# Filler matmuls that keep the TensorEngine busy during the first image's body, written into the next tile's PSUM bank

A Trainium2 kernel in raw Bass, reviewed for correctness before it was run.

## The reference

~~~python
import numpy as np
import jax
import jax.numpy as jnp
def _softmax(x, axis=-1):
    return jax.nn.softmax(x, axis=axis)
def _gelu(x):
    return jax.nn.gelu(x, approximate=True)
def _silu(x):
    return jax.nn.silu(x)
def _sigmoid(x):
    return jax.nn.sigmoid(x)
def _layernorm(x, axis=-1, eps=1e-05):
    m = jnp.mean(x, axis=axis, keepdims=True)
    v = jnp.var(x, axis=axis, keepdims=True)
    return (x - m) / jnp.sqrt(v + eps)
def _scatter_add(tgt, idx, src, axis=0):
    return tgt.at[idx].add(src)
def _segment_sum(src, seg, n):
    return jax.ops.segment_sum(src, seg, n)
kernel_name = 'mk_conv_attn_hybrid_d2_conv_nchw512_r2_1d8b85'
def setup_inputs(seed: int=0):
    np.random.seed(seed)
    _w = jnp.asarray
    def _rec_inputs():
        import jax
        import jax.numpy as jnp
        _gk = jax.random.key(seed)
        x = -0.0002928 + 1 * jax.random.normal(jax.random.fold_in(_gk, 1), (8, 256, 32, 32), jnp.float32)
        return x
    x = _rec_inputs()
    def _L0_conv_setup():
        import jax, jax.numpy as jnp
        import numpy as np
        import math
        N_GROUPS = 32
        N_HEADS = 8
        EPS = 1e-05
        def _group_norm(x, w, b):
            B, C, L = x.shape
            xg = x.reshape(B, N_GROUPS, C // N_GROUPS, L)
            mean = jnp.mean(xg, axis=(2, 3), keepdims=True)
            var = jnp.var(xg, axis=(2, 3), keepdims=True)
            xn = ((xg - mean) * jax.lax.rsqrt(var + EPS)).reshape(B, C, L)
            return xn * w[None, :, None] + b[None, :, None]
        key = jax.random.key(seed)
        ks = jax.random.split(key, 6)
        B, C, Hs, Ws = (8, 256, 32, 32)
        x = jax.random.normal(ks[0], (B, C, Hs, Ws), dtype=jnp.float32)
        gn_w = jnp.ones((C,), dtype=jnp.float32)
        gn_b = jnp.zeros((C,), dtype=jnp.float32)
        w_qkv = jax.random.normal(ks[1], (3 * C, C), dtype=jnp.float32) * 0.02
        b_qkv = jax.random.normal(ks[2], (3 * C,), dtype=jnp.float32) * 0.02
        w_proj = jax.random.normal(ks[3], (C, C), dtype=jnp.float32) * 0.02
        b_proj = jax.random.normal(ks[4], (C,), dtype=jnp.float32) * 0.02
        return {'x': x, 'gn_w': gn_w, 'gn_b': gn_b, 'w_qkv': w_qkv, 'b_qkv': b_qkv, 'w_proj': w_proj, 'b_proj': b_proj}
    _L0_conv_all = _L0_conv_setup()
    _L0_conv_in = {k: v for k, v in _L0_conv_all.items() if k in ('gn_w', 'gn_b', 'w_qkv', 'b_qkv', 'w_proj', 'b_proj')}
    del _L0_conv_all
    def _L1_attn_setup():
        import jax, jax.numpy as jnp
        import numpy as np
        B, N, C, H = (128, 100, 256, 8)
        D = C // H
        BASE = 10000.0
        def _rope(x):
            d = x.shape[-1]
            inv_freq = 1.0 / BASE ** (jnp.arange(0, d, 2, dtype=jnp.float32) / d)
            t = jnp.arange(x.shape[1], dtype=jnp.float32)
            freqs = jnp.outer(t, inv_freq)
            emb = jnp.concatenate([freqs, freqs], axis=-1)
            cos = jnp.cos(emb)[None, :, None, :]
            sin = jnp.sin(emb)[None, :, None, :]
            x1, x2 = (x[..., :d // 2], x[..., d // 2:])
            return x * cos + jnp.concatenate([-x2, x1], axis=-1) * sin
        key = jax.random.key(seed)
        k0, k1, k2 = jax.random.split(key, 3)
        x = jax.random.normal(k0, (B, N, C), jnp.float32)
        Wqk = jax.random.normal(k1, (C, 2 * C), jnp.float32) * C ** (-0.5)
        bqk = jnp.zeros((2 * C,), jnp.float32)
        lepe_w = jax.random.normal(k2, (C, 1, 3), jnp.float32) * 0.3
        lepe_b = jnp.zeros((C,), jnp.float32)
        return {'x': x, 'Wqk': Wqk, 'bqk': bqk, 'lepe_w': lepe_w, 'lepe_b': lepe_b}
    _L1_attn_all = _L1_attn_setup()
    _L1_attn_in = {k: v for k, v in _L1_attn_all.items() if k in ('Wqk', 'bqk', 'lepe_w', 'lepe_b')}
    del _L1_attn_all
    def _L1_ffn_setup():
        import jax, jax.numpy as jnp
        import numpy as np
        def _haar_dwt2(x):
            a = x[:, ::2, ::2]
            b = x[:, ::2, 1::2]
            c = x[:, 1::2, ::2]
            d = x[:, 1::2, 1::2]
            ll = (a + b + c + d) * 0.5
            lh = (a + b - c - d) * 0.5
            hl = (a - b + c - d) * 0.5
            hh = (a - b - c + d) * 0.5
            return (ll, lh, hl, hh)
        def _haar_idwt2(ll, lh, hl, hh):
            a = (ll + lh + hl + hh) * 0.5
            b = (ll + lh - hl - hh) * 0.5
            c = (ll - lh + hl - hh) * 0.5
            d = (ll - lh - hl + hh) * 0.5
            B, H2, W2 = ll.shape
            out = jnp.zeros((B, 2 * H2, 2 * W2), ll.dtype)
            out = out.at[:, ::2, ::2].set(a)
            out = out.at[:, ::2, 1::2].set(b)
            out = out.at[:, 1::2, ::2].set(c)
            out = out.at[:, 1::2, 1::2].set(d)
            return out
        def _interp_linear_last(x, m):
            n = x.shape[-1]
            pos = jnp.linspace(0.0, 1.0, m, dtype=x.dtype) * (n - 1)
            i0 = jnp.clip(jnp.floor(pos).astype(jnp.int32), 0, n - 2)
            w = pos - i0.astype(x.dtype)
            return x[..., i0] * (1.0 - w) + x[..., i0 + 1] * w
        key = jax.random.key(seed)
        k0, k1, k2 = jax.random.split(key, 3)
        b, f, c, hidden = (64, 128, 256, 1024)
        x = jax.random.normal(k0, (b, f, c), dtype=jnp.float32)
        fc1_w = jax.random.normal(k1, (hidden, c), dtype=jnp.float32) * 0.02
        fc1_b = jnp.zeros((hidden,), dtype=jnp.float32)
        fc2_w = jax.random.normal(k2, (c // 2, hidden), dtype=jnp.float32) * 0.02
        fc2_b = jnp.zeros((c // 2,), dtype=jnp.float32)
        return {'x': x, 'fc1_w': fc1_w, 'fc1_b': fc1_b, 'fc2_w': fc2_w, 'fc2_b': fc2_b}
    _L1_ffn_all = _L1_ffn_setup()
    _L1_ffn_in = {k: v for k, v in _L1_ffn_all.items() if k in ('fc1_w', 'fc1_b', 'fc2_w', 'fc2_b')}
    del _L1_ffn_all
    return {'x': x, 'L0_conv_gn_w': _L0_conv_in['gn_w'], 'L0_conv_gn_b': _L0_conv_in['gn_b'], 'L0_conv_w_qkv': _L0_conv_in['w_qkv'], 'L0_conv_b_qkv': _L0_conv_in['b_qkv'], 'L0_conv_w_proj': _L0_conv_in['w_proj'], 'L0_conv_b_proj': _L0_conv_in['b_proj'], 'L1_attn_Wqk': _L1_attn_in['Wqk'], 'L1_attn_bqk': _L1_attn_in['bqk'], 'L1_attn_lepe_w': _L1_attn_in['lepe_w'], 'L1_attn_lepe_b': _L1_attn_in['lepe_b'], 'L1_ffn_fc1_w': _L1_ffn_in['fc1_w'], 'L1_ffn_fc1_b': _L1_ffn_in['fc1_b'], 'L1_ffn_fc2_w': _L1_ffn_in['fc2_w'], 'L1_ffn_fc2_b': _L1_ffn_in['fc2_b']}
def reference(x, L0_conv_gn_w, L0_conv_gn_b, L0_conv_w_qkv, L0_conv_b_qkv, L0_conv_w_proj, L0_conv_b_proj, L1_attn_Wqk, L1_attn_bqk, L1_attn_lepe_w, L1_attn_lepe_b, L1_ffn_fc1_w, L1_ffn_fc1_b, L1_ffn_fc2_w, L1_ffn_fc2_b):
    import jax
    import jax.numpy as jnp
    def _L0_conv_ref(x, gn_w, gn_b, w_qkv, b_qkv, w_proj, b_proj):
        import jax, jax.numpy as jnp
        import numpy as np
        import math
        N_GROUPS = 32
        N_HEADS = 8
        EPS = 1e-05
        def _group_norm(x, w, b):
            B, C, L = x.shape
            xg = x.reshape(B, N_GROUPS, C // N_GROUPS, L)
            mean = jnp.mean(xg, axis=(2, 3), keepdims=True)
            var = jnp.var(xg, axis=(2, 3), keepdims=True)
            xn = ((xg - mean) * jax.lax.rsqrt(var + EPS)).reshape(B, C, L)
            return xn * w[None, :, None] + b[None, :, None]
        B, C, Hs, Ws = x.shape
        L = Hs * Ws
        xf = x.reshape(B, C, L)
        xn = _group_norm(xf, gn_w, gn_b)
        qkv = jnp.einsum('oc,bcl->bol', w_qkv, xn) + b_qkv[None, :, None]
        ch = C // N_HEADS
        qkv = qkv.reshape(B * N_HEADS, 3 * ch, L)
        q, k, v = (qkv[:, :ch], qkv[:, ch:2 * ch], qkv[:, 2 * ch:])
        scale = 1.0 / math.sqrt(math.sqrt(ch))
        weight = jnp.einsum('bct,bcs->bts', q * scale, k * scale)
        weight = jax.nn.softmax(weight.astype(jnp.float32), axis=1).astype(weight.dtype)
        a = jnp.einsum('bts,bcs->bct', weight, v)
        a = a.reshape(B, C, L)
        h = jnp.einsum('oc,bcl->bol', w_proj, a) + b_proj[None, :, None]
        return (xf + h).reshape(B, C, Hs, Ws)
    def _L1_attn_ref(x, Wqk, bqk, lepe_w, lepe_b):
        import jax, jax.numpy as jnp
        import numpy as np
        B, N, C, H = (128, 100, 256, 8)
        D = C // H
        BASE = 10000.0
        def _rope(x):
            d = x.shape[-1]
            inv_freq = 1.0 / BASE ** (jnp.arange(0, d, 2, dtype=jnp.float32) / d)
            t = jnp.arange(x.shape[1], dtype=jnp.float32)
            freqs = jnp.outer(t, inv_freq)
            emb = jnp.concatenate([freqs, freqs], axis=-1)
            cos = jnp.cos(emb)[None, :, None, :]
            sin = jnp.sin(emb)[None, :, None, :]
            x1, x2 = (x[..., :d // 2], x[..., d // 2:])
            return x * cos + jnp.concatenate([-x2, x1], axis=-1) * sin
        b, n, c = x.shape
        h, d = (H, C // H)
        qk = x @ Wqk + bqk
        q = jax.nn.elu(qk[..., :c]) + 1.0
        k = jax.nn.elu(qk[..., c:]) + 1.0
        qh = q.reshape(b, n, h, d)
        kh = k.reshape(b, n, h, d)
        vh = x.reshape(b, n, h, d)
        q_r = _rope(qh).transpose(0, 2, 1, 3)
        k_r = _rope(kh).transpose(0, 2, 1, 3)
        qh = qh.transpose(0, 2, 1, 3)
        kh = kh.transpose(0, 2, 1, 3)
        vh = vh.transpose(0, 2, 1, 3)
        kmean = kh.mean(axis=2)
        z = 1.0 / (jnp.einsum('bhnd,bhd->bhn', qh, kmean) + 1e-06)
        scale = n ** (-0.5)
        kv = jnp.einsum('bhnd,bhne->bhde', k_r * scale, vh * scale)
        out = jnp.einsum('bhnd,bhde->bhne', q_r, kv) * z[..., None]
        out = out.transpose(0, 2, 1, 3).reshape(b, n, c)
        v_ncw = x.transpose(0, 2, 1)
        lepe = jax.lax.conv_general_dilated(v_ncw, lepe_w, window_strides=(1,), padding=[(1, 1)], feature_group_count=c, dimension_numbers=('NCH', 'OIH', 'NCH'))
        lepe = lepe + lepe_b[None, :, None]
        return out + lepe.transpose(0, 2, 1)
    def _L1_ffn_ref(x, fc1_w, fc1_b, fc2_w, fc2_b):
        import jax, jax.numpy as jnp
        import numpy as np
        def _haar_dwt2(x):
            a = x[:, ::2, ::2]
            b = x[:, ::2, 1::2]
            c = x[:, 1::2, ::2]
            d = x[:, 1::2, 1::2]
            ll = (a + b + c + d) * 0.5
            lh = (a + b - c - d) * 0.5
            hl = (a - b + c - d) * 0.5
            hh = (a - b - c + d) * 0.5
            return (ll, lh, hl, hh)
        def _haar_idwt2(ll, lh, hl, hh):
            a = (ll + lh + hl + hh) * 0.5
            b = (ll + lh - hl - hh) * 0.5
            c = (ll - lh + hl - hh) * 0.5
            d = (ll - lh - hl + hh) * 0.5
            B, H2, W2 = ll.shape
            out = jnp.zeros((B, 2 * H2, 2 * W2), ll.dtype)
            out = out.at[:, ::2, ::2].set(a)
            out = out.at[:, ::2, 1::2].set(b)
            out = out.at[:, 1::2, ::2].set(c)
            out = out.at[:, 1::2, 1::2].set(d)
            return out
        def _interp_linear_last(x, m):
            n = x.shape[-1]
            pos = jnp.linspace(0.0, 1.0, m, dtype=x.dtype) * (n - 1)
            i0 = jnp.clip(jnp.floor(pos).astype(jnp.int32), 0, n - 2)
            w = pos - i0.astype(x.dtype)
            return x[..., i0] * (1.0 - w) + x[..., i0 + 1] * w
        b, f, c = x.shape
        ll, lh, hl, hh = _haar_dwt2(x)
        ll_up = _interp_linear_last(ll, c)
        h = jax.nn.gelu(jnp.einsum('bfc,hc->bfh', ll_up, fc1_w) + fc1_b, approximate=False)
        ll_new = jnp.einsum('bfh,oh->bfo', h, fc2_w) + fc2_b
        return _haar_idwt2(ll_new, lh, hl, hh)
    def _gn(v, G=32, eps=1e-05):
        B_, C_, H_, W_ = v.shape
        g = v.reshape(B_, G, C_ // G, H_, W_)
        m = jnp.mean(g, axis=(2, 3, 4), keepdims=True)
        s = jnp.var(g, axis=(2, 3, 4), keepdims=True)
        return ((g - m) / jnp.sqrt(s + eps)).reshape(v.shape)
    def _ln_c(v, eps=1e-06):
        m = jnp.mean(v, axis=1, keepdims=True)
        s = jnp.var(v, axis=1, keepdims=True)
        return (v - m) / jnp.sqrt(s + eps)
    def _ln_t(v, eps=1e-05):
        m = jnp.mean(v, axis=-1, keepdims=True)
        s = jnp.var(v, axis=-1, keepdims=True)
        return (v - m) / jnp.sqrt(s + eps)
    def _to_tokens(v):
        B_, C_, H_, W_ = v.shape
        return v.reshape(B_, C_, H_ * W_).transpose(0, 2, 1)
    def _from_tokens(t, like):
        B_, C_, H_, W_ = like.shape
        return t.transpose(0, 2, 1).reshape(B_, C_, H_, W_)
    x = _L0_conv_ref(x, L0_conv_gn_w, L0_conv_gn_b, L0_conv_w_qkv, L0_conv_b_qkv, L0_conv_w_proj, L0_conv_b_proj)
    t = _to_tokens(x)
    t = t + _L1_attn_ref(_ln_t(t), L1_attn_Wqk, L1_attn_bqk, L1_attn_lepe_w, L1_attn_lepe_b)
    t = t + _L1_ffn_ref(_ln_t(t), L1_ffn_fc1_w, L1_ffn_fc1_b, L1_ffn_fc2_w, L1_ffn_fc2_b)
    x = _from_tokens(t, x)
    return x
_drawn_inputs = setup_inputs
def setup_inputs(seed=0):
    import zlib
    import numpy as np
    out = dict(_drawn_inputs(seed))
    spreads = {'L0_conv_gn_w': (1.0, 0.6),
     'L0_conv_gn_b': (0.0, 0.652),
     'L1_attn_bqk': (0.0, 2.0),
     'L1_attn_lepe_b': (0.0, 0.305),
     'L1_ffn_fc1_b': (0.0, 0.8),
     'L1_ffn_fc2_b': (0.0, 0.289)}
    factors = {'L0_conv_w_qkv': 4.471,
     'L0_conv_b_qkv': 7.305,
     'L0_conv_w_proj': 3.935,
     'L1_attn_Wqk': 28.754,
     'L0_conv_b_proj': 8.0,
     'L1_ffn_fc1_w': 4.923}
    for name, (base, spread) in spreads.items():
        noise = np.random.default_rng([zlib.crc32(name.encode()), seed]).standard_normal(out[name].shape)
        drawn = base * np.exp(spread * noise) if base else spread * noise
        out[name] = jnp.asarray(drawn.astype(out[name].dtype))
    for name, factor in factors.items():
        out[name] = (out[name] * factor).astype(out[name].dtype)
    return out
~~~

## The kernel before

This version passed the check below.

Parts that the change does not touch are left out, as marked.

~~~python
from contextlib import ExitStack
import numpy as np
import concourse.bass as bass
from concourse import mybir
F32 = mybir.dt.float32
F32R = mybir.dt.float32r
ALU = mybir.AluOpType
ACT = mybir.ActivationFunctionType
AX_X = mybir.AxisListType.X
P = 128
B, C, L = 8, 256, 1024
NC = C // P
NG = 2
HG, D = 4, 32
NB = L // P
HALF = 512
HID = 1024
LL = C // 2
GN_SIZE = 8
UNITS = NG * NB * HG
PHASE = NB * HG
DMA = 16
CONSTS = {}
_at = 0
for _name, _width in (("gn_mean", P), ("minus_half", 4), ("eps", 2), ("ident", P), ("head_mask", P),
                      ("head_mean", HG), ("pair_rows", P // 2), ("interp", NC * LL),
                      ("cos_tok", NB * D), ("sin_tok", NB * D),
                      ("cos_ch", L), ("sin_ch", L)):
    CONSTS[_name] = (_at, _at + _width)
    _at += _width
CONST_W = _at
EARLY = CONSTS["ident"][0]
PARAMS = {}
_at = 0
for _name, _width in (("bq", 2), ("bk", 2), ("bproj", 2), ("bqk", 4), ("lepe_w", 6), ("lepe_bias", 6),
                      ("b1", 8), ("b2", 1), ("gn_w", 2), ("gn_b", 2), ("bv", C)):
    PARAMS[_name] = (_at, _at + _width)
    _at += _width
PARAM_W = _at
PE_FIRST = {
    "w1": (25, 27), "pq1": (11, 12), "pv1": (0, 0), "pk1": (19, 20), "gn": (39,), "pq0": (43, 44),
    "pk0": (49, 56), "pv0": (45, 56), "values": (6, 10, 14, 18, 22, 26, 30, 34, 38, 42, 46, 50, 54, 58, 62),
}
ACT_FIRST = {
    "copy": (35, 36), "pq1": (12, 13), "pk1": (20, 20), "apply": (41, 42), "pq0": (43, 44), "pk0": (50, 55),
}
DVE_FIRST = {
    "invert": (4, 8, 12, 16, 20, 24, 28, 32, 36, 40, 44, 48, 52, 56, 60), "w1": (27, 29), "pv1": (1, 3),
    "pq1": (13, 14), "pk1": (21, 21), "stats": (28, 33, 34, 37), "moments": (38,), "gn": (40,), "pq0": (44, 45),
    "pk0": (51, 57), "pv0": (47, 63),
}
POOL_FIRST = {
    "scale": (5, 9, 13, 17, 21, 25, 29, 33, 37, 41, 45, 49, 53, 57, 61), "load": (23,), "squares": (38,),
    "affine": (42,),
}
PE_STEADY = {
    "proj": (4, 5, 7, 8), "x1T": (9, 9, 10, 13), "lnT": (15, 15, 16, 16), "qk": (17, 18, 21, 22, 24, 25, 28, 29),
    "kT": (23, 26, 30, 31), "kv": (28, 33), "den": (31,), "denT": (32,), "out": (35, 37, 40, 41),
    "uT": (39, 39, 41, 42), "rT": (47, 50, 51, 51), "ll": (48,), "fc1": (48, 48, 49, 49, 49, 49, 49, 49),
    "fc2": (52, 53, 55, 56), "pq1": (11, 12), "pv1": (0, 0), "pk1": (19, 20), "gn": (39,), "pq0": (43, 44),
    "pk0": (49, 56), "pv0": (45, 56), "values": (2, 6, 10, 14, 18, 22, 26, 30, 34, 38, 42, 46, 50, 54, 58, 62),
}
ACT_STEADY = {
    "copy": (3, 4, 35, 36), "x1T": (9, 10, 11, 14), "lnT": (15, 15, 16, 16),
    "qk": (18, 18, 21, 22, 24, 25, 28, 30), "den": (31,), "rT": (47, 51, 51, 51), "ll": (48,),
    "fc1": (49, 49, 49, 49, 49, 49, 49, 49), "pq1": (12, 13), "pk1": (20, 20), "apply": (41, 42), "pq0": (43, 44),
    "pk0": (50, 55),
}
DVE_STEADY = {
    "invert": (0, 4, 8, 12, 16, 20, 24, 28, 32, 36, 40, 44, 48, 52, 56, 60), "norm1": (11, 14, 15, 16),
    "norm2": (42, 45, 46, 47), "proj": (5, 6, 9, 9), "x1T": (10, 11, 12, 15),
    "qk": (18, 19, 22, 23, 25, 27, 29, 31), "kT": (24, 27, 31, 32), "kv": (30, 35), "denT": (33,),
    "out": (37, 39, 41, 41), "uT": (40, 40, 42, 43), "fc2": (57,), "up": (61, 63), "pv1": (1, 3), "pq1": (13, 14),
    "pk1": (21, 21), "stats": (28, 33, 34, 37), "moments": (38,), "gn": (40,), "pq0": (44, 45), "pk0": (51, 57),
    "pv0": (47, 63),
}
POOL_STEADY = {
    "scale": (1, 5, 9, 13, 17, 21, 25, 29, 33, 37, 41, 45, 49, 53, 57, 61), "rsqrt1": (12, 12, 13, 15),
    "rsqrt2": (39, 42, 44, 45), "kmean": (32,), "lepe": (15, 19, 21, 21, 21, 23, 24, 24, 24, 25, 25, 26),
    "turn": (28, 32, 34, 35, 36, 36), "pairs": (43, 45, 46, 46), "load": (23,), "squares": (38,), "affine": (42,),
}
PE_LAST = {
    "proj": (4, 5, 7, 8), "x1T": (9, 9, 10, 13), "lnT": (15, 15, 16, 16), "qk": (17, 18, 21, 22, 24, 25, 28, 29),
    "kT": (23, 26, 30, 31), "kv": (28, 33), "den": (31,), "denT": (32,), "out": (35, 37, 40, 41),
    "uT": (39, 39, 41, 42), "rT": (47, 50, 51, 51), "ll": (48,), "fc1": (48, 48, 49, 49, 49, 49, 49, 49),
    "fc2": (52, 53, 55, 56), "pq1": (11, 12), "pv1": (0, 0), "pk1": (19, 20),
    "values": (2, 6, 10, 14, 18, 22, 26, 30, 34, 38, 42, 46, 50, 54, 58, 62),
}
ACT_LAST = {
# ... lines 90 to 93 left out
DVE_LAST = {
    "invert": (0, 4, 8, 12, 16, 20, 24, 28, 32, 36, 40, 44, 48, 52, 56, 60), "norm1": (11, 14, 15, 16),
    "norm2": (42, 45, 46, 47), "proj": (5, 6, 9, 9), "x1T": (10, 11, 12, 15),
    "qk": (18, 19, 22, 23, 25, 27, 29, 31), "kT": (24, 27, 31, 32), "kv": (30, 35), "denT": (33,),
    "out": (37, 39, 41, 41), "uT": (40, 40, 42, 43), "fc2": (57,), "up": (61, 63), "pv1": (1, 3), "pq1": (13, 14),
    "pk1": (21, 21),
}
POOL_LAST = {
    "scale": (1, 5, 9, 13, 17, 21, 25, 29, 33, 37, 41, 45, 49, 53, 57, 61), "rsqrt1": (12, 12, 13, 15),
    "rsqrt2": (39, 42, 44, 45), "kmean": (32,), "lepe": (15, 19, 21, 21, 21, 23, 24, 24, 24, 25, 25, 26),
    "turn": (28, 32, 34, 35, 36, 36), "pairs": (43, 45, 46, 46),
}
PE_TAIL = {
    "proj": (0, 0, 2, 3), "x1T": (2, 3, 5, 5), "lnT": (5, 8, 14, 17), "qk": (20, 21, 23, 23, 23, 24, 34, 36),
    "kT": (25, 36, 39, 39), "kv": (40, 45), "den": (40,), "denT": (45,), "out": (45, 45, 46, 55),
    "uT": (40, 54, 55, 56), "rT": (60, 61, 62, 63), "ll": (56,), "fc1": (62, 63, 63, 63, 63, 63, 63, 63),
    "fc2": (63, 63, 63, 63),
}
ACT_TAIL = {
    "x1T": (0, 0, 0, 1), "lnT": (4, 6, 8, 8), "qk": (14, 22, 25, 36, 37, 39, 40, 55), "den": (56,),
    "rT": (57, 58, 60, 62), "ll": (56,), "fc1": (60, 61, 61, 62, 62, 62, 62, 62), "bias": (2,),
}
DVE_TAIL = {
    "norm1": (6, 10, 18, 21), "norm2": (56, 62, 62, 63), "proj": (1, 1, 3, 4), "x1T": (3, 5, 6, 8),
    "qk": (22, 22, 24, 25, 34, 35, 35, 36), "kT": (25, 35, 38, 39), "kv": (38, 41), "denT": (39,),
    "out": (45, 45, 55, 61), "uT": (46, 55, 61, 61), "fc2": (63,), "up": (63, 63), "lepe": (24, 35, 38),
}
POOL_TAIL = {
    "rsqrt1": (0, 1, 4, 9), "rsqrt2": (62, 62, 62, 63), "kmean": (38,), "lepe": (10, 14, 25, 26, 36, 36),
    "turn": (39, 39, 41, 46, 46, 56), "pairs": (62, 62, 63, 63),
}
STEPS = {
    "PE": {"first": PE_FIRST, "steady": PE_STEADY, "last": PE_LAST, "epilogue": PE_TAIL},
    "ACT": {"first": ACT_FIRST, "steady": ACT_STEADY, "last": ACT_LAST, "epilogue": ACT_TAIL},
    "DVE": {"first": DVE_FIRST, "steady": DVE_STEADY, "last": DVE_LAST, "epilogue": DVE_TAIL},
    "POOL": {"first": POOL_FIRST, "steady": POOL_STEADY, "last": POOL_LAST, "epilogue": POOL_TAIL},
}
def due(engine, kind, s):
    return [(name, n) for name, slots in STEPS[engine][kind].items() for n, slot in enumerate(slots) if slot == s]
FIRST_TILES = [("gn", 0), ("pk0", 0), ("pq0", 0), ("pq0", 1), ("pk0", 1), ("pv0", 0), ("pv0", 1)]
KINDS = ["prologue", "first"] + ["steady"] * (B - 2) + ["last", "epilogue"]
LATER_STEPS = [("fc2", 1), ("fc2", 2), ("fc2", 3)]
SPARE = 4
def tiles_of(kind):
    if kind == "prologue":
        return FIRST_TILES
    return [t for s in range(UNITS) for t in due("PE", kind, s) if t[0] != "values"]
def banks():
    all_banks, last = [], 1
    for kind in KINDS:
        bank, held, n = {}, None, 0
        for tile in tiles_of(kind):
            if kind == "epilogue":
                if tile not in LATER_STEPS:
                    bank[tile] = n % (2 + SPARE)
                    n += 1
            else:
                if tile == LATER_STEPS[-1]:
                    held = None
                if tile not in LATER_STEPS:
                    last = 1 - last if held is None else 1 - held
                    bank[tile] = last
                    if tile == ("fc2", 0):
                        held = last
            if tile in LATER_STEPS:
                bank[tile] = bank[("fc2", 0)]
        all_banks.append(bank)
    return all_banks
BANKS = banks()
LISTS = [[t for t in tiles_of(kind) if t not in LATER_STEPS] for kind in KINDS]
def tile_before(i, tile):
    here, number = LISTS[i + 1], BANKS[i + 1][tile]
    same = [t for t in here[:here.index(tile)] if BANKS[i + 1][t] == number]
    if same:
        return same[-1], 0
    if number >= 2 or i < 0:
        return None, 0
    return [t for t in LISTS[i] if BANKS[i][t] == number][-1], 1
SPLIT = [("pq0", 0), ("pq0", 1), ("pk0", 0), ("pk0", 1), ("pq1", 0), ("pq1", 1), ("pk1", 0), ("pk1", 1)]
def nth_split(b, tile):
    if b == 0 and tile in SPLIT[0:4]:
        return [t for t in FIRST_TILES if t in SPLIT].index(tile)
    return SPLIT.index(tile)
AHEAD = {"gn": 1, "pq0": 1, "pk0": 1, "pv0": 1, "pq1": 0, "pk1": 0, "pv1": 0}
def build(nc, x, wqkv_t, wproj_t, wqk, fc1_t, fc2_t, params, consts, out):
    with ExitStack() as ctx:
        def sb(name, shape, dt=F32):
            return ctx.enter_context(nc.sbuf_tensor(name, shape, dt))
        def sem(name):
            return ctx.enter_context(nc.semaphore(name))
        x_v = x.rearrange("b (c p) h w -> b p c (h w)", p=P)
        out_v = out.rearrange("b (c p) h w -> b p c (h w)", p=P)
# ... lines 186 to 245 left out
        ps_s = [ctx.enter_context(nc.psum_tensor(f"ps_s{n}", [P, L], F32)) for n in range(2)]
        ps_o = ctx.enter_context(nc.psum_tensor("ps_o", [P, L], F32))
        work = [ctx.enter_context(nc.psum_tensor(f"work{n}", [P, HALF], F32)) for n in range(2)]
        epilogue_banks = [work[0][:, :], work[1][:, :]] + [
            ps_s[n // 2][:, HALF * (n % 2):HALF * (n % 2) + HALF] for n in range(SPARE)]
        writing = {"body": -1}
        def bank(tile):
            return epilogue_banks[BANKS[writing["body"] + 1][tile]]
        def const(name):
            return con[:, CONSTS[name][0]:CONSTS[name][1]]
        def param(name, n=None):
            a, b = PARAMS[name]
            return par[:, a:b] if n is None else par[:, a + n:a + n + 1]
        const_in = sem("const_in")
        early_in = sem("early_in")
# ... lines 261 to 286 left out
        made = {}
        for name in dict.fromkeys(t[0] for k in LISTS for t in k):
            made[name] = sem("made_" + name)
        x1_done = sem("x1_done")
# ... lines 291 to 326 left out
        CONST_LOADS, EARLY_LOADS, LATE_LOADS = 2 * DMA, DMA, 5 * DMA
        LACK = 16 * DMA
        READ = {
# ... lines 330 to 343 left out
        def image_of(i, tile):
            return i + AHEAD.get(tile[0], -1)
        def first_k(b, g):
            return isinstance(b, int) and (b, g) == (0, 0)
        def load_image(eng, b):
            eng.wait_ge(made["pk1"], 2 * b)
# ... lines 350 to 356 left out
        def stack_k(eng, b, g, half, done_units=None):
            hi_k, lo_k = (hi_first, lo_first) if first_k(b, g) else (hi, lo)
            if half == 0:
                eng.wait_ge(lo_done, 8 * b + 4 * g + 4)
            elif done_units is not None:
                eng.wait_ge(scores_ready, done_units)
            else:
# ... lines 364 to 383 left out
        def turn_q(eng, b, n):
            g = (0, 1, 0, 0, 1, 1)[n]
            if n < 2:
                eng.wait_ge(q_turned[g], 2 * HG * DMA * (b + 1))
                eng.tensor_tensor(q_half[g], q_half[g], const("sin_ch"), ALU.mult).then_inc(turn_step, 1)
            elif n in (2, 4):
                eng.wait_ge(made["den"], b + 1)
                eng.tensor_tensor(q_ch[:, g, :], q_ch[:, g, :], const("cos_ch"), ALU.mult).then_inc(turn_step, 1)
            else:
                eng.wait_ge(turn_step, 4 * b + 3 + g)
# ... lines 394 to 398 left out
        block = ctx.enter_context(nc.Block())
        def bodies(eng, prologue, body, epilogue):
            for i in range(-1, B + 1):
                kind = KINDS[i + 1]
                writing["body"] = i
                if kind == "prologue":
                    prologue()
                elif kind == "epilogue":
                    epilogue()
                else:
                    body(kind, i, kind != "first", kind != "last")
        @block.sync
        def _(sp):
            def load_residual(b):
                if not (isinstance(b, int) and b == 0):
                    sp.wait_ge(made["uT"], 4 * b)
                sp.dma_start(x1[:, :, :], x_v[b]).then_inc(xres_in, DMA)
            def half_turn(b, g):
                sp.wait_ge(elu_done, 8 * b + 4 * g + 2)
                for h in range(HG):
                    for to, at in ((0, D // 2), (D // 2, 0)):
                        sp.dma_start(q_half[g][D * h + to:D * h + to + D // 2, :],
                                     q_ch[D * h + at:D * h + at + D // 2, g, :]).then_inc(q_turned[g], DMA)
            def spread_band(b):
# ... lines 423 to 430 left out
            def prologue():
# ... lines 432 to 441 left out
                stack_k(sp, 0, 0, 1)
            def body(kind, i, post, ahead):
                if kind != "first":
                    stack_k(sp, i, 0, 1, UNITS * i)
                stack_q(sp, i, 1)
                stack_k(sp, i, 1, 0)
                if post:
                    for g in range(NG):
                        half_turn(i - 1, g)
                stack_k(sp, i, 1, 1, UNITS * i + PHASE)
                load_residual(i)
                if ahead:
# ... lines 454 to 461 left out
            def epilogue():
# ... lines 463 to 467 left out
                sp.wait_ge(stored, NC * DMA * B)
            bodies(sp, prologue, body, epilogue)
        @block.tensor
        def _(pe):
            def claim(kind, i, tile):
                before, earlier = tile_before(i, tile)
                if before is None:
                    return
                signal, per_image, after = READ[before[0]]
                b = image_of(i - earlier, before)
                here = 1 + nth_split(b, before) if before in SPLIT else after(before[1])
                pe.wait_ge(signal, per_image * b + here)
            def scores(i, s):
# ... lines 481 to 490 left out
                if s % PHASE == PHASE // 2:
                    pe.wait_ge(k_stacked_b, 16 * DMA * (2 * i + g + 1))
                if s >= 2 or not (isinstance(i, int) and i == 0):
                    pe.wait_ge(probs_ready, UNITS * i + s - 1)
                for half in range(2):
                    mm = pe.matmul(ps_s[s % 2][:, half * HALF:half * HALF + HALF],
                                   k_st[:, h, j * P:j * P + P],
                                   q_st[g][:, h, half * HALF:half * HALF + HALF], start=True, stop=True)
                mm.then_inc(scores_ready, 1)
            def weigh_values(i, g, j):
                n = 2 * NB * i + NB * g + j
                pe.wait_ge(v_scaled_ready, n + 1)
                for half in range(2):
                    if j == 0 and not (isinstance(i, int) and i == 0 and g == 0):
                        pe.wait_ge(att_done, 4 * i + 2 * g - 1 + half)
                    cols = slice(half * HALF, half * HALF + HALF)
# ... lines 507 to 510 left out
            def project_heads(kind, i, tile):
# ... lines 512 to 516 left out
                for c in range(NC):
                    mm = pe.matmul(bank(tile)[:, :], w_qkv[:, c, col:col + P],
                                   xg[:, c, half * HALF:half * HALF + HALF], start=(c == 0), stop=(c == NC - 1))
                mm.then_inc(made[name], 1)
            def project_values(kind, i, tile):
# ... lines 522 to 524 left out
                for n in range(4):
                    nb = 4 * part + n
                    for c in range(NC):
                        mm = pe.matmul(bank(tile)[:, P * n:P * n + P], xg[:, c, P * nb:P * nb + P],
                                       w_qkv[:, c, col:col + P], start=(c == 0), stop=(c == NC - 1))
                mm.then_inc(made[name], 1)
            def group_means(kind, i, tile):
                pe.wait_ge(gn_math, 9 * image_of(i, tile) + 2)
                pe.matmul(bank(tile)[:, 0:2 * NC], const("gn_mean"),
                          gn_mom[:, :, :].rearrange("p c t -> p (c t)"), start=True, stop=True)\
                  .then_inc(made["gn"], 1)
            def to_tokens(tile, src):
                for n in range(2):
                    for c in range(NC):
                        nb = 2 * tile[1] + n
                        mm = pe.transpose(bank(tile)[:, C * n + P * c:C * n + P * c + P],
                                          src[:, c, P * nb:P * nb + P], const("ident"))
                mm.then_inc(made[tile[0]], 1)
            def to_channels(tile, src):
                c, half = tile[1] % 2, tile[1] // 2
                for n in range(4):
                    mm = pe.transpose(bank(tile)[:, P * n:P * n + P],
                                      src[:, 4 * half + n, P * c:P * c + P], const("ident"))
                mm.then_inc(made[tile[0]], 1)
            def post_tile(kind, i, tile):
                name, n = tile
                b = image_of(i, tile)
                ps = bank(tile)
                if name == "proj":
                    c, half = n % 2, n // 2
# ... lines 555 to 574 left out
                elif name == "kT":
                    g, half = n // 2, n % 2
                    pe.wait_ge(elu_done, 8 * b + 4 * g + 2 + half + 1)
                    for t in range(4):
                        mm = pe.transpose(ps[:, P * t:P * t + P], k_ch[:, half, P * t:P * t + P], const("ident"))
                    mm.then_inc(made[name], 1)
                elif name == "kv":
# ... lines 582 to 590 left out
                elif name == "den":
                    pe.wait_ge(elu_done, 8 * b + 8)
                    pe.wait_ge(kmean_done, 2 * (b + 1))
                    for g in range(NG):
                        for half in range(2):
                            at = D * (2 * g + half)
                            mm = pe.matmul(ps[at:at + D, :], kmean[:, g, :],
                                           q_ch[:, g, half * HALF:half * HALF + HALF], start=True, stop=True)
                    mm.then_inc(made[name], 1)
                elif name == "denT":
                    pe.wait_ge(den_copied, b + 1)
                    for t in range(4):
                        mm = pe.transpose(ps[:, P * t:P * t + P], band[:, P * t:P * t + P], const("ident"))
                    mm.then_inc(made[name], 1)
                elif name == "out":
                    g, half = n % 2, n // 2
                    pe.wait_ge(qrot_done, 2 * b + g + 1)
                    pe.wait_ge(kvc_done, 2 * b + g + 1)
                    for t in range(4):
                        mm = pe.matmul(ps[:, P * t:P * t + P], q_ch[:, g, half * HALF + P * t:half * HALF + P * t + P],
                                       kv_c[:, g, :], start=True, stop=True)
                    mm.then_inc(made[name], 1)
                elif name == "uT":
                    if kind == "epilogue":
                        pe.wait_ge(lepe_tail_step, 3)
                        pe.wait_ge(lepe_step, 12 * (B - 1) + 6)
                    else:
                        pe.wait_ge(lepe_step, 12 * (b + 1))
                    to_tokens(tile, x1)
                elif name == "ll":
                    pe.wait_ge(csum_done, 4 * (b + 1))
                    for nb in range(NB):
                        mm = pe.matmul(ps[:, 64 * nb:64 * nb + 64], csum[:, nb, :], const("pair_rows"),
                                       start=True, stop=True)
                    mm.then_inc(made[name], 1)
                elif name == "fc1":
                    pe.wait_ge(ll_done, b + 1)
                    pe.matmul(ps[:, :], w1[:, P * n:P * n + P], band[:, :], start=True, stop=True)\
                      .then_inc(made[name], 1)
                elif name == "fc2":
                    pe.wait_ge(gelu_done, 8 * (b + 1))
                    for k in (2 * n, 2 * n + 1):
                        mm = pe.matmul(ps[:, :], w2[:, k, :], hid[:, k, :], start=(k == 0), stop=(k == 7))
                    if n == 3:
                        mm.then_inc(made[name], 1)
                elif name == "rT":
                    pe.wait_ge(r_done, 4 * b + 2 * (n // 2) + 2)
                    to_channels(tile, t2)
            def step(kind, i, tile):
                name, n = tile
                if name == "values":
                    n = 2 * NB * i + n - (0 if kind == "first" else 1)
                    weigh_values(n // (2 * NB), n // NB % NG, n % NB)
                elif name == "w1":
                    fold(kind, i, tile)
                elif name in AHEAD:
                    pre_tile(kind, i, tile)
                else:
                    if tile not in LATER_STEPS:
                        claim(kind, i, tile)
                    post_tile(kind, i, tile)
            def fold(kind, i, tile):
                claim(kind, i, tile)
                half = tile[1]
                pe.wait_ge(late_in, LATE_LOADS)
                for c in range(NC):
                    mm = pe.matmul(bank(tile)[:, :], const("interp")[:, LL * c:LL * c + LL],
                                   fc1_nat[:, c, half * HALF:half * HALF + HALF],
                                   start=(c == 0), stop=(c == NC - 1))
                mm.then_inc(made["w1"], 1)
            def warm_up(n):
                for _ in range(n):
                    pe.matmul(ps_s[1][:, 0:P], const("gn_mean"), const("gn_mean"), start=True, stop=True)
            def pre_tile(kind, i, tile):
                claim(kind, i, tile)
                {"g": group_means, "q": project_heads, "k": project_heads,
                 "v": project_values}[tile[0][0 if tile[0] == "gn" else 1]](kind, i, tile)
            def prologue():
                pe.wait_ge(const_in, CONST_LOADS)
                warm_up(8)
                for tile in FIRST_TILES:
                    pre_tile("prologue", -1, tile)
                    if tile[0] == "gn":
                        warm_up(20)
                        pe.wait_ge(weights_ready, 1)
                scores(0, 0)
            def body(kind, i, post, ahead):
                for s in range(UNITS):
                    if s + 1 < UNITS:
                        scores(i, s + 1)
                    elif ahead:
                        scores(i + 1, 0)
                    for tile in due("PE", kind, s):
                        step(kind, i, tile)
            def epilogue():
                weigh_values(B - 1, NG - 1, NB - 1)
                pe.wait_ge(probs_ready, UNITS * B)
                for s in range(UNITS):
                    for tile in due("PE", "epilogue", s):
                        step("epilogue", B, tile)
            bodies(pe, prologue, body, epilogue)
        @block.scalar
        def _(act):
            def exponentials(i, s):
                j, h = s % PHASE // HG, s % HG
                if s >= 2 * HG or not (isinstance(i, int) and i == 0):
                    act.wait_ge(pv_done, 2 * (2 * NB * i + s // HG - 1))
                act.wait_ge(max_ready, UNITS * i + s + 1)
                act.activation(probs[:, j % 2, h, :], ps_s[s % 2][:, :], ACT.Exp, bias=negmax[:, s % 4:s % 4 + 1],
                               accum_out=sums[:, j % 2, h:h + 1]).then_inc(probs_ready, 1)
            def copy_attention(i, g, half):
                act.wait_ge(pv_done, 2 * (2 * NB * i + NB * (g + 1)) - 1 + half)
                if not (isinstance(i, int) and i == 0):
                    act.wait_ge(made["proj"], 4 * i)
                cols = slice(half * HALF, half * HALF + HALF)
                act.copy(att[:, g, cols], ps_o[:, cols]).then_inc(att_done, 1)
            def gn_apply(b, c):
                act.wait_ge(gn_math, 9 * b + 9)
                act.activation(xg[:, c, :], xg[:, c, :], ACT.Identity, bias=gn_sh[:, c:c + 1],
# ... lines 710 to 713 left out
            def high_part(i, tile):
# ... lines 715 to 718 left out
                hi_to = hi_first if is_k and first_k(b, g) else hi
                if not (isinstance(done, int) and done == 0):
                    if is_k:
                        act.wait_ge(q_stacked, 16 * DMA * (done + 1) - LACK)
                    else:
                        act.wait_ge(k_stacked_b, 16 * DMA * done)
                act.wait_ge(made[name], 2 * b + half + 1)
                act.activation(hi_to[:, half * HALF:half * HALF + HALF], bank(tile)[:, :], ACT.Identity,
                               bias=param("bk" if is_k else "bq", g)).then_inc(hi_done, 1)
            def post_tile(i, tile):
                name, n = tile
                b = image_of(i, tile)
                ps = bank(tile)
                if name == "x1T":
                    act.wait_ge(made[name], 4 * b + n + 1)
                    act.copy(tok[:, 2 * n:2 * n + 2, :], ps[:, :].rearrange("p (n c) -> p n c", n=2))\
                       .then_inc(tok_done, 1)
                elif name == "den":
                    if not (isinstance(b, int) and b == 0):
                        act.wait_ge(band_spread, 4 * DMA * b)
                    act.wait_ge(made[name], b + 1)
                    act.copy(band[:, :], ps[:, :]).then_inc(den_copied, 1)
                elif name == "lnT":
                    c, half = n % 2, n // 2
                    if not (isinstance(b, int) and b == 0):
                        act.wait_ge(stored, NC * DMA * b)
                    act.wait_ge(made[name], 4 * b + n + 1)
# ... lines 746 to 781 left out
            def prologue():
                act.wait_ge(const_in, CONST_LOADS)
                act.activation(act_warm[:, :], const("eps")[:, 0:1], ACT.Exp)
                gn_apply(0, 0)
                act.wait_ge(weights_ready, 1)
# ... lines 787 to 789 left out
                stack_first_k(act, [(3, row) for row in range(4)], [first_stacked_act] * HG)
            def body(kind, i, post, ahead):
                for s in range(UNITS):
                    exponentials(i, s)
                    for tile in due("ACT", kind, s):
                        step(kind, i, tile)
            def epilogue():
                for half in range(2):
                    copy_attention(B - 1, 1, half)
                for s in range(UNITS):
                    for tile in due("ACT", "epilogue", s):
                        step("epilogue", B, tile)
            bodies(act, prologue, body, epilogue)
        @block.vector
        def _(dve):
            def carry_wait():
                dve.memset(wait_carrier[:, :], 0.0)
            def maximum(i, s):
                dve.wait_ge(scores_ready, UNITS * i + s + 1)
                dve.tensor_reduce(negmax[:, s % 4:s % 4 + 1], ps_s[s % 2][:, :], AX_X, ALU.max, negate=True)\
                   .then_inc(max_ready, 1)
            def invert_sums(i, g, j):
                n = NB * g + j
                dve.wait_ge(probs_ready, UNITS * i + HG * (n + 1))
                dve.reciprocal(rsums[:, j % 2, :], sums[:, j % 2, :]).then_inc(rsums_ready, 1)
            def gn_statistics(b, n):
# ... lines 816 to 829 left out
            def gn_group(b):
                dve.wait_ge(made["gn"], b + 1)
                dve.tensor_copy(gn_grp[:, :, :].rearrange("p c t -> p (c t)"), bank(("gn", 0))[:, 0:2 * NC])\
                   .then_inc(gn_step, 1)
                if isinstance(b, int) and b == 0:
# ... lines 835 to 837 left out
            def low_part(i, tile):
# ... lines 839 to 843 left out
                hi_from, lo_to = (hi_first, lo_first) if is_k and first_k(b, g) else (hi, lo)
                dve.scalar_tensor_tensor(out=lo_to[:, cols], in0=bank(tile)[:, :],
                                         scalar=param("bk" if is_k else "bq", g),
                                         in1=hi_from[:, cols].bitcast(F32), op0=ALU.add, op1=ALU.subtract)\
                   .then_inc(lo_done, 1)
            def values(i, tile):
                name, part = tile
                g, b = int(name[2]), image_of(i, tile)
                if not (isinstance(b, int) and b == 0):
                    dve.wait_ge(v_scaled_ready, 2 * NB * (b - 1) + NB * (g + 1))
                dve.wait_ge(made[name], 2 * b + part + 1)
                bias = param("bv")[:, P * g:P * g + P].rearrange("p (o c) -> p o c", o=1)
                dve.tensor_tensor(v_tok[g][:, 4 * part:4 * part + 4, :],
                                  bank(tile)[:, :].rearrange("p (n c) -> p n c", n=4),
                                  bias.to_broadcast([P, 4, P]), ALU.add).then_inc(v_done, 1)
            def ln_statistics(b, n, src, step):
# ... lines 860 to 873 left out
            def x1_tokens(n):
                return lambda t: tok[:, 2 * n + t, :]
            def t2_tokens(n):
                return lambda t: t2[:, 2 * n + t, :]
            def four_heads(ap):
                return ap.rearrange("p (n h d) -> p n h d", n=4, h=HG)
            def post_tile(i, tile):
                name, n = tile
                b = image_of(i, tile)
                ps = None if name == "up" else bank(tile)
                if name == "proj":
                    c, half = n % 2, n // 2
# ... lines 886 to 895 left out
                elif name == "kv":
                    dve.wait_ge(made["kv"], 2 * b + n + 1)
                    dve.tensor_tensor(kv_c[:, n, :].rearrange("p (h d) -> p h d", h=HG),
                                      ps[:, 0:D].rearrange("p (o d) -> p o d", o=1).to_broadcast([P, HG, D]),
                                      const("head_mask").rearrange("p (h d) -> p h d", h=HG), ALU.mult)\
                       .then_inc(kvc_done, 1)
                elif name == "kT":
# ... lines 903 to 908 left out
                    def angle(table, a, z):
                        return const(table)[:, 4 * D * half:4 * D * half + 4 * D]\
                            .rearrange("p (n o d) -> p n o d", n=4, o=1)[:, :, :, a:z].to_broadcast([P, 4, HG, z - a])
                    straight, turned = (rot_tok[:, r, rows, :].rearrange("p n (h d) -> p n h d", h=HG) for r in range(2))
                    dve.tensor_tensor(straight, k_t, angle("cos_tok", 0, D), ALU.mult)
                    for to, at in ((0, D // 2), (D // 2, 0)):
                        mu = dve.tensor_tensor(turned[:, :, :, to:to + D // 2], k_t[:, :, :, at:at + D // 2],
                                               angle("sin_tok", to, to + D // 2), ALU.mult)
# ... lines 917 to 973 left out
            def step(kind, i, tile):
# ... lines 975 to 979 left out
                elif name == "w1":
                    dve.wait_ge(made["w1"], n + 1)
                    dve.tensor_copy(w1[:, n * HALF:n * HALF + HALF], bank(tile)[:, :]).then_inc(weights_ready, 1)
                elif name == "norm1":
                    ln_normalise(b, n, x1_tokens(n), ln1_rsqrt, ln1_done)
# ... lines 985 to 1004 left out
            def prologue():
# ... lines 1006 to 1015 left out
                for tile in FIRST_TILES[1:]:
                    if tile in SPLIT:
                        low_part(-1, tile)
                    else:
                        values(-1, tile)
            def body(kind, i, post, ahead):
                for s in range(UNITS):
                    maximum(i, s)
# ... lines 1024 to 1032 left out
        def _(pool):
# ... lines 1034 to 1061 left out
            def rsqrt(step, b, n, done):
                pool.wait_ge(step, 8 * b + 2 * n + 2)
                pool.tensor_tensor(ln_var[:, n, :], ln_mv[:, n, :, 1], const("eps"), ALU.add).then_inc(eps_added, 1)
                pool.wait_ge(eps_added, 8 * b + (4 if step is ln2_step else 0) + n + 1)
                pool.tensor_tensor(ln_rs[:, n, :], ln_var[:, n, :], const("minus_half")[:, 0:2], ALU.pow)\
# ... lines 1067 to 1126 left out
            def prologue():
# ... lines 1128 to 1134 left out
                stack_first_q(pool, (2, 3), first_stacked_pool)
            def body(kind, i, post, ahead):
                for s in range(UNITS):
                    for name, n in due("POOL", kind, s):
# ... lines 1139 to 1145 left out
def constants():
# ... lines 1147 to 1166 left out
    for name, table in (("cos", np.cos(emb)), ("sin", turn * np.sin(emb))):
        con[name + "_tok"][:] = table.reshape(NB, P, D).transpose(1, 0, 2).reshape(P, NB * D)
        con[name + "_ch"][:] = np.tile(table.T, (HG, 1))
    return np.ascontiguousarray(np.concatenate([con[n] for n in CONSTS], axis=1))
def kernel(x, L0_conv_gn_w, L0_conv_gn_b, L0_conv_w_qkv, L0_conv_b_qkv, L0_conv_w_proj, L0_conv_b_proj,
# ... lines 1172 to 1199 left out
    args = [nc.dram_tensor("in_" + n, a.shape, mybir.dt.from_np(a.dtype), kind="ExternalInput").ap()
            for n, a in arrays.items()]
    args.append(nc.dram_tensor("out_x", (B, C, 32, 32), F32, kind="ExternalOutput").ap())
# ... lines 1203 to 1206 left out
~~~

## The change

The first image's body has little TensorEngine work besides the scores, so the array can fall back to its slow clock between bursts. The change adds a "warm" entry to `PE_FIRST` that issues two throwaway matmuls at 35 otherwise quiet slots. Each filler writes into the work bank that the next scheduled tile will use. It first makes that tile's own `claim`, so the previous contents have been read, and the real tile then overwrites the filler with `start=True`.

~~~diff
--- before.py
+++ after.py
@@ -39,8 +39,9 @@
 PARAM_W = _at
 PE_FIRST = {
     "w1": (25, 27), "pq1": (11, 12), "pv1": (0, 0), "pk1": (19, 20), "gn": (39,), "pq0": (43, 44),
     "pk0": (49, 56), "pv0": (45, 56), "values": (6, 10, 14, 18, 22, 26, 30, 34, 38, 42, 46, 50, 54, 58, 62),
+    "warm": (0, 1, 2, 3, 4, 5, 7, 8, 9, 13, 15, 16, 17, 21, 23, 24, 28, 29, 31, 32, 33, 35, 36, 37, 40, 41, 47, 48, 51, 52, 53, 57, 59, 60, 61),
 }
 ACT_FIRST = {
     "copy": (35, 36), "pq1": (12, 13), "pk1": (20, 20), "apply": (41, 42), "pq0": (43, 44), "pk0": (50, 55),
 }
@@ -136,9 +137,9 @@
 SPARE = 4
 def tiles_of(kind):
     if kind == "prologue":
         return FIRST_TILES
-    return [t for s in range(UNITS) for t in due("PE", kind, s) if t[0] != "values"]
+    return [t for s in range(UNITS) for t in due("PE", kind, s) if t[0] not in ("values", "warm")]
 def banks():
     all_banks, last = [], 1
     for kind in KINDS:
         bank, held, n = {}, None, 0
@@ -637,9 +638,11 @@
                     pe.wait_ge(r_done, 4 * b + 2 * (n // 2) + 2)
                     to_channels(tile, t2)
             def step(kind, i, tile):
                 name, n = tile
-                if name == "values":
+                if name == "warm":
+                    keep_warm(kind, i, n)
+                elif name == "values":
                     n = 2 * NB * i + n - (0 if kind == "first" else 1)
                     weigh_values(n // (2 * NB), n // NB % NG, n % NB)
                 elif name == "w1":
                     fold(kind, i, tile)
@@ -660,8 +663,22 @@
                 mm.then_inc(made["w1"], 1)
             def warm_up(n):
                 for _ in range(n):
                     pe.matmul(ps_s[1][:, 0:P], const("gn_mean"), const("gn_mean"), start=True, stop=True)
+            def keep_warm(kind, i, n):
+                slot = PE_FIRST["warm"][n]
+                later = [t for s in range(slot, UNITS) for t in due("PE", kind, s) if t[0] not in ("values", "warm")]
+                tile = later[0] if later else LISTS[i + 2][0]
+                if later:
+                    claim(kind, i, tile)
+                    to = bank(tile)
+                else:
+                    writing["body"] = i + 1
+                    claim(KINDS[i + 2], i + 1, tile)
+                    to = bank(tile)
+                    writing["body"] = i
+                for _ in range(2):
+                    pe.matmul(to[:, 0:P], const("gn_mean"), const("gn_mean"), start=True, stop=True)
             def pre_tile(kind, i, tile):
                 claim(kind, i, tile)
                 {"g": group_means, "q": project_heads, "k": project_heads,
                  "v": project_values}[tile[0][0 if tile[0] == "gn" else 1]](kind, i, tile)
~~~

## The check

The check is the build for the chip, then a run in the instruction-level simulator with its race detector on. The run must end, and the outputs must be finite and agree with the reference within bounds. The ways it can end:

A. it passes
B. a data race: two accesses to the same memory (SBUF, PSUM or DRAM) that nothing orders, a PSUM bank conflict among them
C. a semaphore race: a wait that different increments can meet, or an increment or clear that is not ordered with a wait and can change what the wait sees
D. deadlock or hang: instructions wait on each other for ever, whether the build finds the cycle, the simulator stops, or the run times out
E. NaN or inf turns up in an output or on the way
F. wrong values: finite, but they differ from the reference by more than the check allows
G. a read of memory that was never written or still holds another tile's data, or an access out of bounds
H. the build refuses the kernel: no space, an operand or instruction that the hardware rules do not allow, or a check of the builder such as low-precision accumulation
I. the chip stops the program with an error

## The review, before the run

**What the fillers touch.** The fillers write columns 0:128 of `work[0]` or `work[1]` and read only `const("gn_mean")`. The prologue has already waited for that constant with `pe.wait_ge(const_in, CONST_LOADS)`. They increment no semaphore, so every existing count stays as it was. What must hold is that the target bank has no unread tile in it. Only `claim` on the next tile still to be issued gives that.

**Bank order.** `tiles_of` now excludes "warm", so `BANKS` and `LISTS` are unchanged. The prologue's seven tiles alternate 0,1,0,1,0,1,0. The first body then gives pv1/0 bank 1, pv1/1 bank 0, pq1/0 bank 1, pq1/1 bank 0, pk1/0 bank 1, pk1/1 bank 0, w1/0 bank 1, w1/1 bank 0 and gn bank 1. After these come pq0/0 bank 0, pq0/1 bank 1, pv0/0 bank 0, pk0/0 bank 1, pk0/1 bank 0 and pv0/1 bank 1.

**Which tile counts as "later".** `keep_warm` searches `range(slot, UNITS)`, which includes the filler's own slot. That is right only if no tile runs in that slot before the filler. Of the 35 slots, 34 hold no other tile. Slot 0 is shared: `"pv1": (0, 0)` and "warm" starts at 0.

`due` walks the dictionary in insertion order, and "warm" is the last key. At s=0 the PE therefore issues pv1/0, then pv1/1, then warm 0.

- For warm 0, `later[0]` is ("pv1", 0), which has already been issued.
- `claim` looks up the tile before pv1/0 in bank 1, which is the prologue's pv0/0. That wait was met before pv1/0 itself ran, so it holds nothing back.
- Two matmuls then write `work[1][:, 0:128]`, the first 128 columns of the finished pv1/0 projection.

**The reader.** The DVE reads that bank at its step 1 in `values`: `dve.wait_ge(made[name], 2 * b + part + 1)`, then a `tensor_tensor` over the whole `bank(tile)[:, :]`. `made["pv1"]` reaches 1 at pv1/0's last matmul, before the fillers. Nothing makes the DVE wait for the fillers, and nothing makes the fillers wait for `v_done`. PE write and DVE read of one bank are therefore unordered. If the fillers land first, the first token block of `v_tok[1]` holds the `gn_mean` product plus bias. The Trainium skill's PSUM page also makes a PE write beside a VectorE access to one bank and quadrant a collision.

**Other fillers.**
- Slots 1–9 claim pq1/0 in bank 1 and wait for the DVE's read of pv1/0. The DVE does that at its step 1, needing only scores already issued; for b = 0 `values` has no `v_scaled_ready` wait. This is ordered and cannot lock.
- Slots 13–17 claim pk1/0 behind pq1/0, read by the DVE at step 13. The PE has issued scores 14 by then.
- Slots 21–24 claim w1/0 behind pk1/0 (DVE step 21). Slots 28–37 claim gn behind w1/0 (DVE step 27).
- Slots 40–41 claim pq0/0 behind w1/1 (DVE step 29). Slots 47–48 claim pk0/0 behind pq0/1 (DVE step 45). Slots 51–53 claim pk0/1 behind pv0/0 (DVE step 47).
- Slots 57–61 have no later tile. They take `LISTS[2][0]`, pv1/0 of the next body, in bank 0 behind pk0/1. With `i + 1` = 1 the claim gives `lo_done` 8·1+4 = 12, the DVE's step 57. Scores 58 has been issued, so the DVE can get there. `writing["body"]` is put back afterwards.

**Accumulation.** Every real tile starts its group with `start=True`, and no group is open in the filler's own bank when it is issued, so cleared written-bits do no harm.

**Build.** Shapes match the existing `warm_up` matmul: 128×128 in one bank. `KINDS[i + 2]` and `LISTS[i + 2]` are in range for i = 0.

**Least trusted place.** The inclusive `range(slot, UNITS)` at slot 0, where the filler takes a bank whose tile is made but unread. Wrong values would follow from the same fault, but the race detector should stop the run first, at the start of image 0.

Chances: A 3%, B 90%, C 1%, D 2%, E 0%, F 3%, G 0%, H 1%, I 0%.

Forecast: B

## The result

The version failed with a data race.

~~~text
PsumBankConflict: PSUM bank conflict (core 0): DVE READ(work1) and the earlier PE WRITE(work1) both use PSUM bank 7, partitions 0-31, and nothing orders them: the earlier instruction is PE instruction #74 and engine DVE is only synchronized with PE instructions through #65. Two engines may not access one 2048-byte PSUM bank within the same 32-partition quadrant at the same time, reads included and whether or not their bytes overlap (here partitions 0-127 on PE and 0-127 on DVE): the bank is one single-ported RAM per partition and the hardware does not arbitrate. On trn2 the NEFF runs to completion and NRT reports TRAINIUM_NC_ERROR_TYPE_PSUM_COLLISION (NRT_EXEC_COMPLETED_WITH_ERR, code 1004), a colliding read can return corrupted data and a colliding Activation or DVE write is mostly dropped; measured for every pairing of a PE write, an Activation read or write and a DVE read or write in one block, clean across quadrants and across banks. Order the two with a semaphore wait, or put them on different banks. (neuron-cc's scheduler fences such pairs, in a pass concourse does not run; Tile serializes the accesses to each PSUM bank.)
Prior Instruction I-1190 :  PE Matmult wait:S[v_done]>=1 out=[dt.float32@work1_set:[[512, 128], [1, 128]]] in=[dt.float32@con_set:[[3274, 128], [1, 128]], dt.float32@con_set:[[3274, 128], [1, 128]]] start_tensor_calc=True stop_tensor_calc=True tile_size=(128, 128) tile_position=(0, 0) 
Current Instruction I-10301 : DVE TensorTensor wait:S[made_pv1]>=1 out=[dt.float32@v_tok1_set:[[1024, 128], [1, 512]]] in=[dt.float32@work1_set:[[512, 128], [1, 512]], dt.float32@par_set+163:[[291, 128], [0, 4], [1, 128]]] op=AluOpType.add  update:S[v_done]++1
~~~

## The repair

A later version passed the same check. Against the failing version:

~~~diff
--- before.py
+++ after.py
@@ -659,20 +659,20 @@
                 for c in range(NC):
                     mm = pe.matmul(bank(tile)[:, :], const("interp")[:, LL * c:LL * c + LL],
                                    fc1_nat[:, c, half * HALF:half * HALF + HALF],
                                    start=(c == 0), stop=(c == NC - 1))
                 mm.then_inc(made["w1"], 1)
             def warm_up(n):
                 for _ in range(n):
                     pe.matmul(ps_s[1][:, 0:P], const("gn_mean"), const("gn_mean"), start=True, stop=True)
             def keep_warm(kind, i, n):
-                slot = PE_FIRST["warm"][n]
-                later = [t for s in range(slot, UNITS) for t in due("PE", kind, s) if t[0] not in ("values", "warm")]
+                order = [t for s in range(UNITS) for t in due("PE", kind, s)]
+                later = [t for t in order[order.index(("warm", n)):] if t[0] not in ("values", "warm")]
                 tile = later[0] if later else LISTS[i + 2][0]
                 if later:
                     claim(kind, i, tile)
                     to = bank(tile)
                 else:
                     writing["body"] = i + 1
                     claim(KINDS[i + 2], i + 1, tile)
                     to = bank(tile)
                     writing["body"] = i
~~~

## Why

**The fault.** `keep_warm` chooses the bank it may scribble on with `later = [t for s in range(slot, UNITS) for t in due("PE", kind, s) ...]`. This means "every tile whose slot number is not smaller than mine", while the filler needs "every tile issued after me".

The two differ only where a filler shares a slot with a tile. In `PE_FIRST` that is slot 0: `"pv1": (0, 0)`, and "warm" begins with 0. `due` walks the dictionary in insertion order and "warm" is the last key, so at s=0 the PE issues pv1/0, pv1/1 and then warm 0.

**What is issued in body 0 (nothing orders steps 4 and 5 against each other).**
1. pv1/0 fills `work1` (bank 1 in the kernel's numbering) and increments `made["pv1"]` to 1.
2. pv1/1 fills `work0`.
3. Warm 0 computes `later[0]` = pv1/0, already issued. `claim` looks up the tile before pv1/0 in that bank, the prologue's pv0/0, whose read is the first `v_done` increment. The message shows exactly this: `wait:S[v_done]>=1`. The wait was already met before pv1/0 itself ran, so it orders nothing new.
4. The first filler writes `work1[:, 0:128]`.
5. The DVE's `values` for pv1/0 waits only for `made_pv1>=1` and reads all 512 columns of `work1`.

**The arithmetic fits the message.** Matmuls and transposes shown on the PE queue, counted from 1:
- the prologue has `warm_up(8)` to #8, gn #9, `warm_up(20)` to #29, four head tiles of two to #37, pv0/0 and pv0/1 of eight each to #53, and scores 0 to #55;
- body 0 has scores 1 to #57, pv1/0 to #65, pv1/1 to #73, and the first filler at #74.

The tool names PE instruction #74 as the writer and says the DVE is synchronized "only ... through #65". #65 is pv1/0's last matmul, the one that carries the increment. The count treats waits as attached to instructions and assumes the omitted lines issue no other PE instruction. Both numbers come out exactly.

**What the repair does.** `order` lists everything due on the PE in issue order, and `later` starts at `order.index(("warm", n))`. For warm 0 the first real tile behind it is now pq1/0 (slot 11), also in `work1`. Its `claim` waits for the reader of pv1/0. Counting pv0/0, pv0/1 and pv1/0, that is the third `v_done` increment, though the `READ` table that spells the value is left out.

The fillers therefore start only after the DVE has read the bank. This is a cure, because it adds the missing edge from the reader to the writer and does not merely hide the pair. It does not lock: the reader comes at DVE step 1, needs scores 1, and the PE issues those before the fillers of s=0. The passing run agrees.

**What has nothing to do with it.** The other 34 fillers share no slot with a tile, so both versions pick the same bank for them. The branch for `LISTS[i + 2][0]`, the switching of `writing["body"]`, and the exclusion of "warm" in `tiles_of` were sound and are unchanged.

**Not settled.** The checker stopped at the first conflict, so the wrong values were never seen. No timing is shown, so whether the fillers gain any speed is open.

## On a chip

It can do harm on a chip. By the Trainium skill's page "PSUM — Partial Sum Buffer", a TensorE write that meets a VectorE access in one bank and quadrant raises `PSUM_COLLISION` and the read may return wrong data; by the code, if the fillers land before the read with no overlap, the first 128 columns of pv1/0 are replaced and `v_tok[1]` is wrong with no collision to report. If the read ends before the fillers start, nothing is lost. Which of these happens depends on timing that was not run.

## The review in hindsight

The review named the fault and its letter. The deciding step was comparing the 35 filler slots with the tile slots, finding that only slot 0 is shared, and then reading `due` for the order inside that slot: "the PE therefore issues pv1/0, then pv1/1, then warm 0".

From there it asked what the claim made by warm 0 actually waits for, and found the prologue's pv0/0, "met before pv1/0 itself ran". The message confirms that wait as `S[v_done]>=1`. It also named the right reader, the `values` call on pv1/0 that waits only for `made["pv1"]`, and kept race ahead of wrong values because the detector stops first.

Its clearance of the other fillers held: the repaired version issues them with the same claims and passed. One sentence is loose: "nothing makes the fillers wait for `v_done`". They do wait for it, at the value 1 that was already met, and not at the value that the read of pv1/0 brings. It could have counted the PE instructions up to the filler, but nothing in the forecast depended on that.

## What to carry to other kernels

When extra work is slotted into a static schedule and borrows a buffer "of the next tile", derive "next" from the issue order, including the order inside one slot, and not from slot numbers. Check the slots that the new work shares with old entries first. A wait that the same engine already passed for an earlier instruction adds no new order: work out which access it covers, and compare that with the last access to the buffer. A filler that writes PSUM needs the same reader-to-writer edge as a real tile, even though its result is thrown away.
